# Feed-forward phase: LayerNorm statistics taken one tile earlier, and the transposes of the quantised hidden tile moved later in the chunk loop

A Trainium2 kernel in raw Bass, reviewed for correctness before it was run.

## The reference

~~~python
import numpy as np
import jax
import jax.numpy as jnp
def _softmax(x, axis=-1):
    return jax.nn.softmax(x, axis=axis)
def _gelu(x):
    return jax.nn.gelu(x, approximate=True)
def _silu(x):
    return jax.nn.silu(x)
def _sigmoid(x):
    return jax.nn.sigmoid(x)
def _layernorm(x, axis=-1, eps=1e-05):
    m = jnp.mean(x, axis=axis, keepdims=True)
    v = jnp.var(x, axis=axis, keepdims=True)
    return (x - m) / jnp.sqrt(v + eps)
def _scatter_add(tgt, idx, src, axis=0):
    return tgt.at[idx].add(src)
def _segment_sum(src, seg, n):
    return jax.ops.segment_sum(src, seg, n)
kernel_name = 'mk_xattn_ffn_d1_seqx_r2_350d89'
def setup_inputs(seed: int=0):
    np.random.seed(seed)
    _w = jnp.asarray
    def _rec_inputs():
        import jax
        import jax.numpy as jnp
        _rk = jax.random.key(seed)
        x = 7.22e-05 + 1 * jax.random.normal(jax.random.fold_in(_rk, 1), (16, 224, 512), jnp.float32)
        _lenS = 224 - jax.random.randint(jax.random.fold_in(_rk, 7), (16,), 0, max(1, 224 // 4) + 1, jnp.int32)
        _lenS2 = 750 - jax.random.randint(jax.random.fold_in(_rk, 8), (16,), 0, max(1, 750 // 4) + 1, jnp.int32)
        _ctx_768P = jax.random.normal(jax.random.fold_in(_rk, 11), (16, 16, 384), jnp.float32)
        _ctx_768c = jax.random.dirichlet(jax.random.fold_in(_rk, 511), 0.3 * jnp.ones((16,), jnp.float32), (16, 750))
        _ctx_768t = jnp.einsum('bsk,bkd->bsd', _ctx_768c, _ctx_768P)
        _ctx_768t = _ctx_768t * jax.lax.rsqrt(jnp.mean(jnp.square(_ctx_768t)) + 1e-12) * 0.953939
        ctx_768 = -0.000191848 + 0.999787 * (_ctx_768t + 0.3 * jax.random.normal(jax.random.fold_in(_rk, 611), (16, 750, 384), jnp.float32))
        return (x, ctx_768)
    x, ctx_768 = _rec_inputs()
    def _L0_xattn_setup():
        import jax, jax.numpy as jnp
        import numpy as np
        DIM_Q = 512
        DIM_KV = 384
        N_HEADS = 4
        def _split_heads(x):
            b, l, d = x.shape
            return x.reshape(b, l, N_HEADS, d // N_HEADS).transpose(0, 2, 1, 3)
        key = jax.random.key(seed)
        ks = jax.random.split(key, 7)
        b, lq, lkv = (4, 1024, 1024)
        q = jax.random.normal(ks[0], (b, lq, DIM_Q), dtype=jnp.float32)
        kv = jax.random.normal(ks[1], (b, lkv, DIM_KV), dtype=jnp.float32)
        s_q = 1.0 / np.sqrt(DIM_Q)
        s_kv = 1.0 / np.sqrt(DIM_KV)
        Wq = jax.random.normal(ks[2], (DIM_Q, DIM_Q), dtype=jnp.float32) * s_q
        Wk = jax.random.normal(ks[3], (DIM_Q, DIM_KV), dtype=jnp.float32) * s_kv
        Wv = jax.random.normal(ks[4], (DIM_Q, DIM_KV), dtype=jnp.float32) * s_kv
        Wo = jax.random.normal(ks[5], (DIM_Q, DIM_Q), dtype=jnp.float32) * s_q
        bo = jax.random.normal(ks[6], (DIM_Q,), dtype=jnp.float32) * 0.01
        return {'q': q, 'kv': kv, 'Wq': Wq, 'Wk': Wk, 'Wv': Wv, 'Wo': Wo, 'bo': bo}
    _L0_xattn_all = _L0_xattn_setup()
    _L0_xattn_in = {k: v for k, v in _L0_xattn_all.items() if k in ('Wq', 'Wk', 'Wv', 'Wo', 'bo')}
    del _L0_xattn_all
    def _L0_ffn_setup():
        import jax, jax.numpy as jnp
        import numpy as np
        EPS = 1e-05
        def act_quant(x):
            scale = 127.0 / jnp.clip(jnp.max(jnp.abs(x), axis=-1, keepdims=True), EPS, None)
            q = jnp.clip(jnp.round(x * scale), -128.0, 127.0) / scale
            return x + jax.lax.stop_gradient(q - x)
        def weight_quant(w):
            scale = 1.0 / jnp.clip(jnp.mean(jnp.abs(w)), EPS, None)
            q = jnp.clip(jnp.round(w * scale), -1.0, 1.0) / scale
            return w + jax.lax.stop_gradient(q - w)
        def bitlinear(x, w):
            return act_quant(x) @ weight_quant(w).T
        key = jax.random.key(seed)
        k1, k2, k3, k4 = jax.random.split(key, 4)
        H, I = (512, 2048)
        B, S = (4, 2048)
        init = 0.02
        x = jax.random.normal(k1, (B, S, H), dtype=jnp.float32)
        w_gate = jax.random.normal(k2, (I, H), dtype=jnp.float32) * init
        w_up = jax.random.normal(k3, (I, H), dtype=jnp.float32) * init
        w_down = jax.random.normal(k4, (H, I), dtype=jnp.float32) * init
        return {'x': x, 'w_gate': w_gate, 'w_up': w_up, 'w_down': w_down}
    _L0_ffn_all = _L0_ffn_setup()
    _L0_ffn_in = {k: v for k, v in _L0_ffn_all.items() if k in ('w_gate', 'w_up', 'w_down')}
    del _L0_ffn_all
    return {'x': x, 'ctx_768': ctx_768, 'L0_xattn_Wq': _L0_xattn_in['Wq'], 'L0_xattn_Wk': _L0_xattn_in['Wk'], 'L0_xattn_Wv': _L0_xattn_in['Wv'], 'L0_xattn_Wo': _L0_xattn_in['Wo'], 'L0_xattn_bo': _L0_xattn_in['bo'], 'L0_ffn_w_gate': _L0_ffn_in['w_gate'], 'L0_ffn_w_up': _L0_ffn_in['w_up'], 'L0_ffn_w_down': _L0_ffn_in['w_down']}
def reference(x, ctx_768, L0_xattn_Wq, L0_xattn_Wk, L0_xattn_Wv, L0_xattn_Wo, L0_xattn_bo, L0_ffn_w_gate, L0_ffn_w_up, L0_ffn_w_down):
    import jax
    import jax.numpy as jnp
    def _L0_xattn_ref(q, kv, Wq, Wk, Wv, Wo, bo):
        import jax, jax.numpy as jnp
        import numpy as np
        DIM_Q = 512
        DIM_KV = 384
        N_HEADS = 4
        def _split_heads(x):
            b, l, d = x.shape
            return x.reshape(b, l, N_HEADS, d // N_HEADS).transpose(0, 2, 1, 3)
        qp = q @ Wq.T
        kp = kv @ Wk.T
        vp = kv @ Wv.T
        qh, kh, vh = (_split_heads(qp), _split_heads(kp), _split_heads(vp))
        scale = (DIM_Q // N_HEADS) ** (-0.5)
        scores = jnp.einsum('bhqd,bhkd->bhqk', qh, kh) * scale
        attn = jax.nn.softmax(scores, axis=-1)
        ctx = jnp.einsum('bhqk,bhkd->bhqd', attn, vh)
        b, h, lq, hd = ctx.shape
        ctx = ctx.transpose(0, 2, 1, 3).reshape(b, lq, h * hd)
        return ctx @ Wo.T + bo
    def _L0_ffn_ref(x, w_gate, w_up, w_down):
        import jax, jax.numpy as jnp
        import numpy as np
        EPS = 1e-05
        def act_quant(x):
            scale = 127.0 / jnp.clip(jnp.max(jnp.abs(x), axis=-1, keepdims=True), EPS, None)
            q = jnp.clip(jnp.round(x * scale), -128.0, 127.0) / scale
            return x + jax.lax.stop_gradient(q - x)
        def weight_quant(w):
            scale = 1.0 / jnp.clip(jnp.mean(jnp.abs(w)), EPS, None)
            q = jnp.clip(jnp.round(w * scale), -1.0, 1.0) / scale
            return w + jax.lax.stop_gradient(q - w)
        def bitlinear(x, w):
            return act_quant(x) @ weight_quant(w).T
        g = bitlinear(x, w_gate)
        u = bitlinear(x, w_up)
        h = jnp.square(jax.nn.relu(g)) * u
        return bitlinear(h, w_down)
    x = x + _L0_xattn_ref(_layernorm(x, axis=-1), ctx_768, L0_xattn_Wq, L0_xattn_Wk, L0_xattn_Wv, L0_xattn_Wo, L0_xattn_bo)
    x = x + _L0_ffn_ref(_layernorm(x, axis=-1), L0_ffn_w_gate, L0_ffn_w_up, L0_ffn_w_down)
    return x
_drawn_inputs = setup_inputs
def setup_inputs(seed=0):
    import zlib
    import numpy as np
    out = dict(_drawn_inputs(seed))
    spreads = {}
    factors = {'L0_xattn_bo': 6.205}
    for name, (base, spread) in spreads.items():
        noise = np.random.default_rng([zlib.crc32(name.encode()), seed]).standard_normal(out[name].shape)
        drawn = base * np.exp(spread * noise) if base else spread * noise
        out[name] = jnp.asarray(drawn.astype(out[name].dtype))
    for name, factor in factors.items():
        out[name] = (out[name] * factor).astype(out[name].dtype)
    return out
~~~

## The kernel before

This version passed the check below.

Parts that the change does not touch are left out, as marked.

~~~python
import concourse.bass as bass
from concourse import mybir
from contextlib import ExitStack
fp32 = mybir.dt.float32
fp32r = mybir.dt.float32r
fp16 = mybir.dt.float16
bf16 = mybir.dt.bfloat16
int32 = mybir.dt.int32
int8 = mybir.dt.int8
ALU = mybir.AluOpType
ACT = mybir.ActivationFunctionType
AX = mybir.AxisListType
B, LQ, D = 16, 224, 512
LK, DC = 750, 384
H, HD = 4, 128
FF = 2048
TOK = B * LQ
QT, QR = 2, LQ // 2
KT, KR = 6, LK // 6
KD, KC = D // 128, DC // 128
BANK = 512
CA = 376
ATT_SCALE = float(HD) ** -0.5
LN_EPS = 1e-5
Q_EPS = 1e-5
QMAX = 127.0
ROUND = 1536.0
GUESS = 1597463007.0
NEWTON = 3
PIECE = 1024
PIECES = D * FF // 128 // PIECE
AT_ONCE = 4
HALF = 3 * PIECES // AT_ONCE
PIECE_AFTER = [5, 25, 28, 29]
assert 2 * HALF < B - 1 and AT_ONCE == len(PIECE_AFTER)
ORDER = [("S", 0, 0), ("S", 0, 1), ("V", 0), ("S", 1, 0), ("S", 1, 1), ("V", 1), ("V", 2),
         ("T", 0, 0), ("T", 0, 1), ("S", 2, 0), ("S", 2, 1), ("PV", 0),
# ... lines 38 to 40 left out
NEXT = ("K", "XT", "Q")
FIRST = [u for u in ORDER if u[0] in NEXT]
LAST = [u for u in ORDER if u[0] not in NEXT]
SPLIT = ("V", "T", "PV", "K", "XT", "Q")
UNITS = len(ORDER)
SPLITS = sum(u[0] in SPLIT for u in ORDER)
SLOTS = 4
VCHAIN = 6
PCHAIN = 4 * NEWTON - 1
# ... lines 50 to 68 left out
def attention(nc, x, kvT, wqT, wkT, wvT, woT, wffn, ident_d, x1_d, ternary, wmean):
    with ExitStack() as ctx:
        def sb(name, shape, dt=fp32):
            return ctx.enter_context(nc.sbuf_tensor("a_" + name, shape, dt))
        def sem(name):
            return ctx.enter_context(nc.semaphore("a_" + name))
# ... lines 75 to 114 left out
        psum = [ctx.enter_context(nc.psum_tensor(f"a_unit{i}", [128, 2 * BANK], fp32)) for i in range(SLOTS)]
# ... lines 116 to 145 left out
        WIDE = slice(BANK - CA, BANK - CA + LK)
        TR = slice(BANK - 3 * QR, BANK + 3 * QR)
# ... lines 148 to 158 left out
        def _(sp):
# ... lines 160 to 187 left out
            def batch(b, last, pieces):
                if not last:
                    sp.wait_ge(units_filled, Units(ORDER, b).filled(-1) - QT)
                    load_x(xln, b + 1, xln_in)
                load_piece(b, 0, pieces)
                if not last:
                    sp.wait_ge(kv_lo_done, b + 1)
                    load_stage(b + 1)
# ... lines 196 to 206 left out
        def _(pool):
# ... lines 208 to 232 left out
            def batch(b, last, pieces):
                for h in range(H):
                    for q in range(QT):
                        normalise(b, h, q)
                    if h == 1 and not last:
                        newton(b + 1)
                    if h == 0 and not last:
                        pool.wait_ge(units_filled, Units(ORDER, b).filled(ORDER.index(("V", 2))))
                        load_hi(b + 1)
# ... lines 242 to 265 left out
        def _(act):
# ... lines 267 to 271 left out
            def batch(units, b):
                for j, u in units:
                    if b is None and u == ("XT", 0):
                        split_weight(1)
                    if u[0] == "S":
# ... lines 277 to 292 left out
        def _(dve):
            def split_weight(i):
                n = list(weights)[i]
                dve.wait_ge(w_hi_done, i + 1)
                nc.vector.tensor_tensor(w_lo[n][:], w_stage[i % 2][:, 0:weights[n][1], :],
                                        w_hi[n][:].bitcast(fp32), ALU.subtract).then_inc(w_lo_done, 1)
            def layernorm_stats(b):
                done = [VCHAIN * b]
                def link(*instructions):
# ... lines 302 to 360 left out
            def batch(units, b, last=False, pieces=None):
                for j, u in units:
                    slot = units.slot(j)
                    if b is None and u == ("XT", 0):
                        split_weight(1)
                    if u == ("K", 2):
# ... lines 367 to 380 left out
                    else:
# ... lines 382 to 388 left out
                        ins.then_inc(lo_done, 1)
                    if j >= 2 and units.order[j - 2][0] == "S":
                        invert_sum(b, *units.order[j - 2][1:])
                    if u == ("V", 0) and not last:
                        layernorm_stats(b + 1)
                    if u == ("S", H - 1, QT - 1) and not last:
                        split_kv(b + 1)
                    if pieces and j in PIECE_AFTER:
                        use_piece(b, PIECE_AFTER.index(j), pieces)
            dve.sem_inc(x1_done, QT)
            dve.sem_inc(piece_used, 2)
            layernorm_stats(0)
            split_weight(0)
            split_kv(0)
# ... lines 403 to 408 left out
        def _(pe):
            def product(out, left, right, start, stop):
                pairs = ((left[1], right[0]), (left[0], right[1]), (left[0], right[0]))
                for n, (a, c) in enumerate(pairs):
                    last = nc.tensor.matmul(out, a, c, start=start and n == 0, stop=stop and n == 2)
                return last
            def both(hi, lo, *at):
# ... lines 416 to 467 left out
            def wait_operands(units, b, j, kind, *a):
                following = 0 if b is None else b + 1
                if kind == "K" and a[0] == 0:
                    pe.wait_ge(kv_lo_done, following + 1)
                if kind == "XT":
                    pe.wait_ge(xn_done, QT * following + a[0] + 1)
                if kind == "Q" and b is None:
                    pe.wait_ge(w_lo_done, 2)
                if kind == "O" and a[0] == 0:
                    pe.wait_ge(w_lo_done, 4)
                if kind == "Q":
                    pe.wait_ge(lo_done, units.split(("XT", QT - 1)))
                if kind == "S" and j == 0:
                    pe.wait_ge(lo_done, units.split_before)
                if kind == "T":
                    pe.wait_ge(probs_done, head_tile(b, *a))
                if kind == "PV":
                    pe.wait_ge(lo_done, units.split(("T", a[0], QT - 1)))
                if kind == "O" and a[0] == 0:
                    pe.wait_ge(lo_done, units.split(("PV", H - 1)))
            def wait_slot(units, b, j):
                if j >= SLOTS:
                    u = units.order[j - SLOTS]
                    if u[0] == "S":
                        pe.wait_ge(exp_done, head_tile(b, *u[1:]))
                    elif u[0] == "O":
                        pe.wait_ge(x1_done, QT * b + u[1] + 1 + QT)
                    else:
                        pe.wait_ge(lo_done, units.split(u))
                elif b is not None and j >= SLOTS - QT:
                    pe.wait_ge(x1_done, QT * b + j - (SLOTS - QT) + 1)
            def batch(units, b):
                for j, u in units:
                    wait_operands(units, b, j, *u)
                    wait_slot(units, b, j)
                    fill(units.slot(j), *u)
            pe.wait_ge(w_lo_done, 1)
            pe.wait_ge(const_in, 16)
            batch(Units(FIRST), None)
            pe.wait_ge(w_lo_done, 3)
            over_batches(pe, lambda b, last, _: batch(Units(LAST if last else ORDER, b), b))
TILES = TOK // 128
CHUNKS = FF // BANK
FT = FF // 128
LINKS = 17
def feed_forward(nc, x1_d, bo, ternary, wmean, ident16_d, out):
    with ExitStack() as ctx:
        def sb(name, shape, dt=fp32):
            return ctx.enter_context(nc.sbuf_tensor("f_" + name, shape, dt))
        def sem(name):
            return ctx.enter_context(nc.semaphore("f_" + name))
        def ps(name, shape, dt=fp32):
            return ctx.enter_context(nc.psum_tensor("f_" + name, shape, dt))
        w = [sb(n, [128, PIECES, PIECE], bf16) for n in ("gate", "up", "down_w")]
        gate, up, down_w = (z[:, :, :] for z in w)
        wg, wu = (z.rearrange("p (t c) n -> p t (c n)", t=KD) for z in (gate, up))
        wd = down_w.rearrange("p t (c n) -> p (t c) n", n=D)
        bias = sb("bias", [128, D])
        gate2up = sb("gate2up", [128, 1])
        down_q = sb("down_q", [128, 1])
        ident = sb("ident", [128, 128], fp16)
        xl = sb("xl", [128, D])
        xr = sb("xr", [128, D])
        stats = sb("stats", [128, 6])
        mv = sb("mv", [128, 2])
        vare, half, rstd, newt = (sb(n, [128, 1]) for n in ("vare", "half", "rstd", "newt"))
        minus_half_var = sb("minus_half_var", [128, 1])
        one_half = sb("one_half", [128, 1])
        xmax, xclip, xrec, xscale, xstep, xcube = (sb(n, [128, 1]) for n in
                                                  ("xmax", "xclip", "xrec", "xscale", "xstep", "xcube"))
        hfac = sb("hfac", [128, 2])
        hmax2 = sb("hmax2", [128, 2])
        hmax, hclip, hrec, hscale = (sb(n, [128, 1]) for n in ("hmax", "hclip", "hrec", "hscale"))
        ystep = sb("ystep", [128, 1])
        xq = sb("xq", [128, D], fp16)
        xqT = sb("xqT", [128, KD, 128], bf16)
        r = sb("r", [128, CHUNKS, BANK])
        h = sb("h", [128, FF])
        hq = sb("hq", [128, FF], fp16)
        hqT = sb("hqT", [128, FT, 128], bf16)
        gu = [ps(f"gu{i}", [128, 2, BANK]) for i in range(2)]
        hT = [ps(f"hT{i}", [128, FT // 2, 128], fp16) for i in range(2)]
        down = ps("down", [128, D])
        xT = ps("xT", [128, KD, 128], fp16)
        const_in = sem("const_in")
        wchain = sem("wchain")
        w_ready = [sem(f"w_ready{m}") for m in range(3)]
        xl_in = sem("xl_in")
        xl_biased = sem("xl_biased")
        xr_biased = sem("xr_biased")
        xr_in = sem("xr_in")
        one_half_set = sem("one_half_set")
        guess_done = sem("guess_done")
        rstd_done = sem("rstd_done")
        pchain = sem("pchain")
        vchain = sem("vchain")
        xq_done = sem("xq_done")
        xT_filled = sem("xT_filled")
        xqT_done = sem("xqT_done")
        gate_filled = sem("gate_filled")
        up_filled = sem("up_filled")
        relu_done = sem("relu_done")
        square_done = sem("square_done")
        h_done = sem("h_done")
        hscale_done = sem("hscale_done")
        hq_done = sem("hq_done")
        hT_filled = sem("hT_filled")
        hqT_done = sem("hqT_done")
        down_filled = sem("down_filled")
        y_done = sem("y_done")
        y_stored = sem("y_stored")
        block = ctx.enter_context(nc.Block())
        def over_tiles(engine, step):
            step(0, True, 2)
            with engine.Fori(1, TILES - 2) as i:
                step(i, False, 2)
            step(TILES - 2, False, 1)
            step(TILES - 1, False, 0)
        @block.sync
        def _(sp):
            def load_xl(i):
                sp.dma_start(xl[:], x1_d[bass.ds(i * 128, 128), :]).then_inc(xl_in, 16)
            def load_xr(i):
                sp.wait_ge(y_stored, 16 * i + 16)
                sp.dma_start(xr[:], x1_d[bass.ds(i * 128, 128), :]).then_inc(xr_in, 16)
            def store(i):
                sp.wait_ge(y_done, i + 2)
                sp.dma_start(out[bass.ds(i * 128, 128), :], xr[:]).then_inc(y_stored, 16)
            sp.sem_inc(y_stored, 16)
            load_xl(0)
            sp.dma_start(bias[:], bo.to_broadcast([128, D])).then_inc(const_in, 16)
            sp.dma_start(ident[:], ident16_d).then_inc(const_in, 16)
            sp.wait_ge(xq_done, 1)
            load_xl(1)
            def step(i, first, left):
                if not first:
                    load_xr(i - 1)
                if left == 2:
                    sp.wait_ge(xq_done, i + 2)
                    load_xl(i + 2)
                if not first:
                    store(i - 1)
            over_tiles(sp, step)
            load_xr(TILES - 1)
            store(TILES - 1)
            sp.wait_ge(y_stored, 16 * TILES + 16)
        @block.gpsimd
        def _(pool):
            nc.gpsimd.memset(one_half[:], 1.5).then_inc(one_half_set, 1)
            pool.wait_ge(one_half_set, 1)
            def newton(i):
                pool.wait_ge(guess_done, i + 1)
                for n in range(NEWTON):
                    steps = [lambda: nc.gpsimd.tensor_tensor(newt[:], rstd[:], rstd[:], ALU.mult),
                             lambda: nc.gpsimd.tensor_tensor(newt[:], newt[:], minus_half_var[:], ALU.mult),
                             lambda: nc.gpsimd.tensor_tensor(newt[:], newt[:], one_half[:], ALU.add),
                             lambda: nc.gpsimd.tensor_tensor(rstd[:], rstd[:], newt[:], ALU.mult)]
                    for k, s in enumerate(steps):
                        if 4 * n + k < PCHAIN:
                            s().then_inc(pchain, 1)
                            pool.wait_ge(pchain, PCHAIN * i + 4 * n + k + 1)
                        else:
                            s().then_inc(rstd_done, 1)
            def add_bias(x1, arrived, signal, i):
                pool.wait_ge(arrived, 16 * i + 16)
                nc.gpsimd.tensor_tensor(x1[:], x1[:], bias[:], ALU.add).then_inc(signal, 1)
            pool.wait_ge(const_in, 32)
            add_bias(xl, xl_in, xl_biased, 0)
            newton(0)
            add_bias(xl, xl_in, xl_biased, 1)
            def step(i, first, left):
                if left:
                    newton(i + 1)
                if not first:
                    add_bias(xr, xr_in, xr_biased, i - 1)
                if left == 2:
                    add_bias(xl, xl_in, xl_biased, i + 2)
            over_tiles(pool, step)
            add_bias(xr, xr_in, xr_biased, TILES - 1)
        @block.scalar
        def _(act):
            def copy_xT(i):
                act.wait_ge(xT_filled, i + 1)
                nc.scalar.activation(xqT[:], xT[:], ACT.Copy, bias=-ROUND).then_inc(xqT_done, 1)
            def copy_hT(i):
                for n in range(2):
                    act.wait_ge(hT_filled, 2 * i + n + 1)
                    nc.scalar.activation(hqT[:, n * FT // 2:(n + 1) * FT // 2, :], hT[n][:], ACT.Copy, bias=-ROUND)\
                        .then_inc(hqT_done, 1)
            def convert(m):
                nc.scalar.activation(w[m][:], ternary[:, m * PIECES:(m + 1) * PIECES, :], ACT.Copy)\
                    .then_inc(w_ready[m], 1)
            def quantise_h(i):
                act.wait_ge(hscale_done, i + 1)
                nc.scalar.activation(hq[:], h[:], ACT.Copy, bias=ROUND, scale=hscale[:]).then_inc(hq_done, 1)
            convert(1)
            copy_xT(0)
            def step(i, first, left):
                if not first:
                    quantise_h(i - 1)
                for c in range(CHUNKS):
                    if c == 2 and not first:
                        copy_hT(i - 1)
                    act.wait_ge(gate_filled, CHUNKS * i + c + 1)
                    if not first:
                        act.wait_ge(h_done, CHUNKS * (i - 1) + c + 1)
                    nc.scalar.activation(r[:, c, :], gu[c % 2][:, 0, :], ACT.Relu).then_inc(relu_done, 1)
                    act.wait_ge(relu_done, CHUNKS * i + c + 1)
                    nc.scalar.activation(r[:, c, :], r[:, c, :], ACT.Square).then_inc(square_done, 1)
                if left:
                    copy_xT(i + 1)
            over_tiles(act, step)
            quantise_h(TILES - 1)
            copy_hT(TILES - 1)
        @block.vector
        def _(dve):
            done = [0]
            def link(ins, sem_=wchain):
                ins.then_inc(sem_, 1)
                done[0] = done[0] + 1
                dve.wait_ge(sem_, done[0])
            def layernorm_stats(i):
                dve.wait_ge(xl_biased, i + 1)
                nc.vector.bn_stats(stats[:], xl[:]).then_inc(vchain, 1)
                done[0] = done[0] + 1
                dve.wait_ge(vchain, done[0])
                nc.vector.memset(half[:], 0.0)
                link(nc.vector.bn_aggr(mv[:], stats[:]), vchain)
                link(nc.vector.tensor_scalar(vare[:], mv[:, 1:2], LN_EPS, None, ALU.add), vchain)
                link(nc.vector.tensor_scalar(half[:].bitcast(int32), vare[:].bitcast(int32), 1, None,
                                             ALU.arith_shift_right), vchain)
                nc.vector.tensor_scalar(minus_half_var[:], vare[:], -0.5, None, ALU.mult)
                nc.vector.tensor_scalar(rstd[:].bitcast(int32), half[:].bitcast(int32), -1.0, GUESS,
                                        ALU.mult, ALU.add).then_inc(guess_done, 1)
            def quantise_x(i, odd):
                dve.wait_ge(rstd_done, i + 1)
                link(nc.vector.tensor_scalar(xl[:], xl[:], mv[:, 0:1], rstd[:], ALU.subtract, ALU.mult), vchain)
                link(nc.vector.tensor_reduce(xmax[:], xl[:], AX.X, ALU.max, apply_absolute_value=True), vchain)
                link(nc.vector.tensor_scalar(xclip[:], xmax[:], Q_EPS, None, ALU.max), vchain)
                link(nc.vector.reciprocal(xrec[:], xclip[:]), vchain)
                link(nc.vector.tensor_scalar(xscale[:], xrec[:], QMAX, None, ALU.mult), vchain)
                nc.vector.tensor_scalar(xq[:], xl[:], xscale[:], ROUND, ALU.mult, ALU.add).then_inc(xq_done, 1)
                link(nc.vector.tensor_scalar(xstep[:], xclip[:], 1.0 / QMAX, None, ALU.mult), vchain)
                link(nc.vector.tensor_scalar(xcube[:], xstep[:], xstep[:], xstep[:], ALU.mult, ALU.mult), vchain)
            link(nc.vector.tensor_scalar(gate2up[:], wmean[:, 0:1], wmean[:, 0:1], wmean[:, 1:2], ALU.mult, ALU.mult))
            link(nc.vector.tensor_scalar(down_q[:], wmean[:, 2:3], 1.0 / QMAX, None, ALU.mult))
            done[0] = 0
            nc.vector.tensor_copy(w[0][:], ternary[:, 0:PIECES, :]).then_inc(w_ready[0], 1)
            layernorm_stats(0)
            quantise_x(0, 0)
            nc.vector.tensor_copy(w[2][:], ternary[:, 2 * PIECES:, :]).then_inc(w_ready[2], 1)
            ahead = done[0]
            dve.sem_inc(y_done, 1)
            def output_step(i):
                dve.wait_ge(y_done, i + 1)
                link(nc.vector.tensor_scalar(ystep[:], hclip[:], down_q[:], None, ALU.mult), vchain)
            def residual(i):
                dve.wait_ge(down_filled, i + 1)
                dve.wait_ge(xr_biased, i + 1)
                nc.vector.scalar_tensor_tensor(xr[:], down[:], ystep[:], xr[:], ALU.mult, ALU.add)\
                    .then_inc(y_done, 1)
            def step(i, first, left):
                done[0] = ahead + (0 if first else (i - 1) * LINKS + FIRST_LINKS[0])
                start = done[0]
                if not first:
                    output_step(i - 1)
                link(nc.vector.tensor_scalar(hfac[:, 0:1], xcube[:], gate2up[:], None, ALU.mult), vchain)
                if left:
                    layernorm_stats(i + 1)
                for c in range(CHUNKS):
                    if c == 2 and left:
                        quantise_x(i + 1, None)
                    dve.wait_ge(square_done, CHUNKS * i + c + 1)
                    dve.wait_ge(up_filled, CHUNKS * i + c + 1)
                    nc.vector.tensor_tensor(h[:, c * BANK:(c + 1) * BANK], gu[c % 2][:, 1, :], r[:, c, :],
                                            ALU.mult).then_inc(h_done, 1)
                    if c >= CHUNKS - 2:
                        dve.wait_ge(h_done, CHUNKS * i + c + 1)
                        part = h[:, :(c + 1) * BANK] if c == CHUNKS - 2 else h[:, c * BANK:]
                        at = c - (CHUNKS - 2)
                        ins = nc.vector.tensor_reduce(hmax2[:, at:at + 1], part, AX.X, ALU.max,
                                                      apply_absolute_value=True)
                link(ins, vchain)
                link(nc.vector.tensor_reduce(hmax[:], hmax2[:], AX.X, ALU.max), vchain)
                link(nc.vector.tensor_scalar(hclip[:], hmax[:], hfac[:, 0:1], Q_EPS, ALU.mult, ALU.max), vchain)
                link(nc.vector.reciprocal(hrec[:], hclip[:]), vchain)
                nc.vector.tensor_scalar(hscale[:], hrec[:], hfac[:, 0:1], QMAX, ALU.mult, ALU.mult)\
                    .then_inc(hscale_done, 1)
                if not first:
                    residual(i - 1)
                return done[0] - start
            FIRST_LINKS = [0]
            FIRST_LINKS[0] = step(0, True, 2)
            assert FIRST_LINKS[0] + 1 == LINKS, FIRST_LINKS
            with dve.Fori(1, TILES - 2) as i:
                step(i, False, 2)
            step(TILES - 2, False, 1)
            step(TILES - 1, False, 0)
            output_step(TILES - 1)
            residual(TILES - 1)
        @block.tensor
        def _(pe):
            def transpose_x(i):
                pe.wait_ge(xq_done, i + 1)
                for k in range(KD):
                    last = nc.tensor.transpose(xT[:, k, :], xq[:, k * 128:(k + 1) * 128], ident[:])
                last.then_inc(xT_filled, 1)
            def transpose_h(i):
                pe.wait_ge(hq_done, i + 1)
                for n in range(2):
                    for t in range(FT // 2):
                        at = (n * FT // 2 + t) * 128
                        last = nc.tensor.transpose(hT[n][:, t, :], hq[:, at:at + 128], ident[:])
                    last.then_inc(hT_filled, 1)
            def down_half(i, n):
                pe.wait_ge(hqT_done, 2 * i + n + 1)
                if n == 0:
                    pe.wait_ge(y_done, i + 1)
                for t in range(n * FT // 2, (n + 1) * FT // 2):
                    last = nc.tensor.matmul(down[:], hqT[:, t, :], wd[:, t, :], start=t == 0, stop=t == FT - 1)
                if n == 1:
                    last.then_inc(down_filled, 1)
            pe.wait_ge(const_in, 32)
            transpose_x(0)
            for m in range(3):
                pe.wait_ge(w_ready[m], 1)
            def step(i, first, left):
                pe.wait_ge(xqT_done, i + 1)
                for c in range(CHUNKS):
                    if c == 2 and not first:
                        transpose_h(i - 1)
                    for n, (side, used, filled) in enumerate(((wg, relu_done, gate_filled),
                                                              (wu, h_done, up_filled))):
                        if not first or c >= 2:
                            pe.wait_ge(used, CHUNKS * i + c - 1)
                        for k in range(KD):
                            ins = nc.tensor.matmul(gu[c % 2][:, n, :], xqT[:, k, :],
                                                   side[:, k, c * BANK:(c + 1) * BANK],
                                                   start=k == 0, stop=k == KD - 1)
                        ins.then_inc(filled, 1)
                if not first:
                    down_half(i - 1, 0)
                if left:
                    transpose_x(i + 1)
                if not first:
                    down_half(i - 1, 1)
            over_tiles(pe, step)
            transpose_h(TILES - 1)
            down_half(TILES - 1, 0)
            down_half(TILES - 1, 1)
def kernel(x, ctx_768, L0_xattn_Wq, L0_xattn_Wk, L0_xattn_Wv, L0_xattn_Wo, L0_xattn_bo,
           L0_ffn_w_gate, L0_ffn_w_up, L0_ffn_w_down):
    import numpy as np
    import concourse.bacc as bacc
    from concourse.bass_utils import run_bass_kernel_spmd
    def pieces(a):
        a = np.asarray(a).T
        a = a.reshape(a.shape[0] // 128, 128, a.shape[1]).transpose(1, 0, 2)
        return a.reshape(128, PIECES, PIECE).transpose(1, 0, 2)
    def turned(a):
        return np.ascontiguousarray(np.asarray(a).T)
    nc = bacc.Bacc("TRN2", target_bir_lowering=False, num_devices=1)
    arrays = {
        "in_x": np.ascontiguousarray(np.asarray(x)).reshape(TOK, D),
        "in_kvT": np.ascontiguousarray(np.transpose(np.asarray(ctx_768), (0, 2, 1))),
        "in_wqT": turned(L0_xattn_Wq), "in_wkT": turned(L0_xattn_Wk),
        "in_wvT": turned(L0_xattn_Wv), "in_woT": turned(L0_xattn_Wo),
        "in_bo": np.ascontiguousarray(np.asarray(L0_xattn_bo)).reshape(1, D),
        "in_wffn": np.concatenate([pieces(w) for w in (L0_ffn_w_gate, L0_ffn_w_up, L0_ffn_w_down)]),
        "in_ident": np.eye(128, dtype=np.float32), "in_ident16": np.eye(128, dtype=np.float16),
    }
    t = {n: nc.dram_tensor(n, a.shape, mybir.dt.from_np(a.dtype), kind="ExternalInput").ap()
         for n, a in arrays.items()}
    x1 = nc.dram_tensor("x1", (TOK, D), fp32, kind="Internal").ap()
    out = nc.dram_tensor("out_y", (TOK, D), fp32, kind="ExternalOutput").ap()
    with ExitStack() as ctx:
        ternary = ctx.enter_context(nc.sbuf_tensor("ternary", [128, 3 * PIECES, PIECE], int8))
        wmean = ctx.enter_context(nc.sbuf_tensor("wmean", [128, 3], fp32))
        attention(nc, t["in_x"], t["in_kvT"], t["in_wqT"], t["in_wkT"], t["in_wvT"], t["in_woT"], t["in_wffn"],
                  t["in_ident"], x1, ternary, wmean)
        feed_forward(nc, x1, t["in_bo"], ternary, wmean, t["in_ident16"], out)
    r = run_bass_kernel_spmd(nc, [arrays], core_ids=[0])
    return r.results[0]["out_y"].reshape(B, LQ, D)
~~~

## The change

The change reorders work in the feed-forward pipeline to hide latency. The LayerNorm statistics of a tile, and the Newton iteration on GpSimd that follows them, now start a whole step ahead: tile 1 in the prologue, tile i + 2 at the end of step i, right after `hscale` is published. The Vector engine then starts each step without the statistics ahead of the gate/up products. The transposes of the previous tile's quantised hidden values, and their copies out of PSUM, move from chunk 2 to the last chunk so that TensorE waits less for `hq`.

~~~diff
--- before.py
+++ after.py
@@ -665,9 +665,9 @@
             def step(i, first, left):
                 if not first:
                     quantise_h(i - 1)
                 for c in range(CHUNKS):
-                    if c == 2 and not first:
+                    if c == CHUNKS - 1 and not first:
                         copy_hT(i - 1)
                     act.wait_ge(gate_filled, CHUNKS * i + c + 1)
                     if not first:
                         act.wait_ge(h_done, CHUNKS * (i - 1) + c + 1)
@@ -715,8 +715,9 @@
             nc.vector.tensor_copy(w[0][:], ternary[:, 0:PIECES, :]).then_inc(w_ready[0], 1)
             layernorm_stats(0)
             quantise_x(0, 0)
             nc.vector.tensor_copy(w[2][:], ternary[:, 2 * PIECES:, :]).then_inc(w_ready[2], 1)
+            layernorm_stats(1)
             ahead = done[0]
             dve.sem_inc(y_done, 1)
             def output_step(i):
                 dve.wait_ge(y_done, i + 1)
@@ -731,10 +732,8 @@
                 start = done[0]
                 if not first:
                     output_step(i - 1)
                 link(nc.vector.tensor_scalar(hfac[:, 0:1], xcube[:], gate2up[:], None, ALU.mult), vchain)
-                if left:
-                    layernorm_stats(i + 1)
                 for c in range(CHUNKS):
                     if c == 2 and left:
                         quantise_x(i + 1, None)
                     dve.wait_ge(square_done, CHUNKS * i + c + 1)
@@ -752,8 +751,10 @@
                 link(nc.vector.tensor_scalar(hclip[:], hmax[:], hfac[:, 0:1], Q_EPS, ALU.mult, ALU.max), vchain)
                 link(nc.vector.reciprocal(hrec[:], hclip[:]), vchain)
                 nc.vector.tensor_scalar(hscale[:], hrec[:], hfac[:, 0:1], QMAX, ALU.mult, ALU.mult)\
                     .then_inc(hscale_done, 1)
+                if left == 2:
+                    layernorm_stats(i + 2)
                 if not first:
                     residual(i - 1)
                 return done[0] - start
             FIRST_LINKS = [0]
@@ -793,9 +794,9 @@
                 pe.wait_ge(w_ready[m], 1)
             def step(i, first, left):
                 pe.wait_ge(xqT_done, i + 1)
                 for c in range(CHUNKS):
-                    if c == 2 and not first:
+                    if c == CHUNKS - 1 and not first:
                         transpose_h(i - 1)
                     for n, (side, used, filled) in enumerate(((wg, relu_done, gate_filled),
                                                               (wu, h_done, up_filled))):
                         if not first or c >= 2:
~~~

## The check

The check is the build for the chip, then a run in the instruction-level simulator with its race detector on. The run must end, and the outputs must be finite and agree with the reference within bounds. The ways it can end:

A. it passes
B. a data race: two accesses to the same memory (SBUF, PSUM or DRAM) that nothing orders, a PSUM bank conflict among them
C. a semaphore race: a wait that different increments can meet, or an increment or clear that is not ordered with a wait and can change what the wait sees
D. deadlock or hang: instructions wait on each other for ever, whether the build finds the cycle, the simulator stops, or the run times out
E. NaN or inf turns up in an output or on the way
F. wrong values: finite, but they differ from the reference by more than the check allows
G. a read of memory that was never written or still holds another tile's data, or an access out of bounds
H. the build refuses the kernel: no space, an operand or instruction that the hardware rules do not allow, or a check of the builder such as low-precision accumulation
I. the chip stops the program with an error

## The review, before the run

Constants: TOK = 3584, so TILES = 28 and CHUNKS = 4. `over_tiles` runs step 0 (left 2), steps 1..25 in the loop (left 2), step 26 (left 1) and step 27 (left 0).

**Moved transposes.** `transpose_h(i-1)` and `copy_hT(i-1)` both move to c == 3, so PE and ACT still agree on order.
- `hq`: `quantise_h(i)` waits on `hscale_done`. That follows DVE's chunk 3, which waits on `up_filled` 4i+4, which PE issues after `transpose_h(i-1)`. Safe.
- `hT`: `transpose_h(i)` waits on `hq_done` i+1, which ACT issues after `copy_hT(i-1)`. Safe.
- `hqT`: `copy_hT(i-1)` waits on `hT_filled`, which PE issues after `down_half(i-2, 1)`. Safe.
- No cycle: PE chunk 3 needs only `relu_done` and `h_done` of 4i+2, and ACT reaches both before its copy.
- PSUM: 4 + 2 + 1 + 1 = 8 banks, unchanged.

**Earlier statistics, data side.**
- `xl`: `load_xl(i+2)` waits on `xq_done` i+2, which the last reader in `quantise_x(i+1)` increments. `layernorm_stats(i+2)` waits on `xl_biased` i+3. Safe.
- `rstd` and `minus_half_var`: `quantise_x(i+1)` has already waited on `rstd_done` i+2, so GpSimd is finished before DVE overwrites them. `mv` was read by a linked instruction. Safe.
- Prologue: tile 1 needs `xl_biased` 2, reached after `load_xl(1)`, which needs only `xq_done` 1. Safe.
- `newton(i+1)` finds `guess_done` i+2 from the previous step. The last statistics call, for tile 27, is in step 25. Safe.
- Waiting on `xl_biased` i+3 before `residual(i-1)` makes no cycle. GpSimd needs `xr` of tile i-1, whose load needs only the store of tile i-2, hence `residual(i-2)` from the previous step.

**The `vchain` count.** This place deserves the least trust. Every DVE link waits for an absolute value, and each step recomputes its base:
`done[0] = ahead + (0 if first else (i - 1) * LINKS + FIRST_LINKS[0])`.
This assumes that every step before i, other than step 0, makes exactly LINKS = 17 increments.

`layernorm_stats` makes 4 increments and `quantise_x` makes 7. The output step and `hfac` make 1 each, and the maximum/reciprocal tail makes 4.
- Prologue: 4 + 7 + 4, so `ahead` = 15 (it was 11).
- Step 0: 1 + 7 + 4 + 4 = 16. `assert FIRST_LINKS[0] + 1 == LINKS` still holds, so the build raises nothing.
- Steps 1..25: 1 + 1 + 7 + 4 + 4 = 17 each.
- Step 26 has left == 1. The old guard `if left:` gave it the statistics, for 17. The new guard `if left == 2:` drops them while `quantise_x(27)` stays, for 1 + 1 + 7 + 4 = 13.

On entry to step 26, the base is 15 + 25·17 + 16 = 456 and the semaphore is 15 + 16 + 25·17 = 456. They agree. Step 26 leaves the semaphore at 469.

On entry to step 27, the base is 15 + 26·17 + 16 = 473. `output_step(26)` issues its `ystep` instruction, which raises `vchain` to 470, and `link` then waits for 474. Only DVE increments `vchain`, and DVE is the engine waiting, so the wait can never be met.

Before the change the base on entry to step 27 was 11 + 16 + 26·17 = 469, equal to the real count. The total of increments has not changed; four of them moved out of step 26 into the prologue, and `ahead` now counts them. Nothing corrects the base for a 13-link step.

DVE stops, tiles 26 and 27 never get their residual, and SP waits for ever on `y_done`. The earlier tiles show no race or wrong value that would come first. Arithmetic, dtypes and shapes are unchanged.

Chances: A 2%, B 2%, C 2%, D 91%, E 0.5%, F 1%, G 0.5%, H 0.5%, I 0.5%.

Forecast: D.

## The result

The version deadlocked.

~~~text
DeadlockException: Deadlock detected!
simulate(): machine quiescent with 44 timeline(s) still parked — deadlock:
  core 0 I-4037: parked on SemWait { wait: SyncWait { sync_type: semaphore, id: 158, ant_name: Some("f_y_done"), wait_mode: sem_ge_imm, wait_value: Some(28), wait_reg: None }, receive_overhead_ns: 0 }
  core 0 I-4204: parked on SemWait { wait: SyncWait { sync_type: semaphore, id: 139, ant_name: Some("f_xr_in"), wait_mode: sem_ge_imm, wait_value: Some(448), wait_reg: None }, receive_overhead_ns: 35 }
  core 0 I-4339: parked on SemWait { wait: SyncWait { sync_type: semaphore, id: 155, ant_name: Some("f_hT_filled"), wait_mode: sem_ge_imm, wait_value: Some(53), wait_reg: None }, receive_overhead_ns: 8 }
  core 0 I-4341: parked on DeviceAcquire { device: Engine { engine: Activation, component: WAIT_STAGE }, role: OTHER, parts: DeviceParts { mask: 65535, mode: 0 } }
  core 0 I-4343: parked on DeviceAcquire { device: Engine { engine: Activation, component: WAIT_STAGE }, role: OTHER, parts: DeviceParts { mask: 65535, mode: 0 } }
  core 0 I-4626: parked on SemWait { wait: SyncWait { sync_type: semaphore, id: 144, ant_name: Some("f_vchain"), wait_mode: sem_ge_imm, wait_value: Some(474), wait_reg: None }, receive_overhead_ns: 7 }
  core 0 I-4629: parked on DeviceAcquire { device: Engine { engine: DVE, component: WAIT_STAGE }, role: OTHER, parts: DeviceParts { mask: 65535, mode: 0 } }
  core 0 I-4932: parked on DeviceAcquire { device: Engine { engine: PE, component: WAIT_STAGE }, role: OTHER, parts: DeviceParts { mask: 65535, mode: 0 } }
  core 0 I-4932: parked on SemWait { wait: SyncWait { sync_type: semaphore, id: 152, ant_name: Some("f_h_done"), wait_mode: sem_ge_imm, wait_value: Some(109), wait_reg: None }, receive_overhead_ns: 29 }
  core 0 I-4933: parked on DeviceAcquire { device: Engine { engine: PE, component: WAIT_STAGE }, role: OTHER, parts: DeviceParts { mask: 65535, mode: 0 } }
  core 0 I-4934: parked on DeviceAcquire { device: Engine { engine: PE, component: WAIT_STAGE }, role: OTHER, parts: DeviceParts { mask: 65535, mode: 0 } }
  core 0 I-4935: parked on DeviceAcquire { device: Engine { engine: PE, component: WAIT_STAGE }, role: OTHER, parts: DeviceParts { mask: 65535, mode: 0 } }
  core 0 I-4937: parked on DeviceAcquire { device: Engine { engine: PE, component: WAIT_STAGE }, role: OTHER, parts: DeviceParts { mask: 65535, mode: 0 } }
  core 0 I-4938: parked on DeviceAcquire { device: Engine { engine: PE, component: WAIT_STAGE }, role: OTHER, parts: DeviceParts { mask: 65535, mode: 0 } }
[cut]
~~~

## The repair

A later version passed the same check. Against the failing version:

~~~diff
--- before.py
+++ after.py
@@ -503,18 +503,19 @@
                     fill(units.slot(j), *u)
             pe.wait_ge(w_lo_done, 1)
             pe.wait_ge(const_in, 16)
             batch(Units(FIRST), None)
             pe.wait_ge(w_lo_done, 3)
             over_batches(pe, lambda b, last, _: batch(Units(LAST if last else ORDER, b), b))
 TILES = TOK // 128
 CHUNKS = FF // BANK
 FT = FF // 128
+STATS_LINKS = 4
 LINKS = 17
 def feed_forward(nc, x1_d, bo, ternary, wmean, ident16_d, out):
     with ExitStack() as ctx:
         def sb(name, shape, dt=fp32):
             return ctx.enter_context(nc.sbuf_tensor("f_" + name, shape, dt))
         def sem(name):
             return ctx.enter_context(nc.semaphore("f_" + name))
         def ps(name, shape, dt=fp32):
             return ctx.enter_context(nc.psum_tensor("f_" + name, shape, dt))
@@ -651,39 +652,43 @@
                 nc.scalar.activation(xqT[:], xT[:], ACT.Copy, bias=-ROUND).then_inc(xqT_done, 1)
             def copy_hT(i):
                 for n in range(2):
                     act.wait_ge(hT_filled, 2 * i + n + 1)
                     nc.scalar.activation(hqT[:, n * FT // 2:(n + 1) * FT // 2, :], hT[n][:], ACT.Copy, bias=-ROUND)\
                         .then_inc(hqT_done, 1)
             def convert(m):
                 nc.scalar.activation(w[m][:], ternary[:, m * PIECES:(m + 1) * PIECES, :], ACT.Copy)\
                     .then_inc(w_ready[m], 1)
-            def quantise_h(i):
-                act.wait_ge(hscale_done, i + 1)
-                nc.scalar.activation(hq[:], h[:], ACT.Copy, bias=ROUND, scale=hscale[:]).then_inc(hq_done, 1)
+            def quantise_h(i, n):
+                if n == 0:
+                    act.wait_ge(hscale_done, i + 1)
+                half_h = slice(n * FF // 2, (n + 1) * FF // 2)
+                nc.scalar.activation(hq[:, half_h], h[:, half_h], ACT.Copy, bias=ROUND, scale=hscale[:])\
+                    .then_inc(hq_done, 1)
             convert(1)
             copy_xT(0)
             def step(i, first, left):
-                if not first:
-                    quantise_h(i - 1)
                 for c in range(CHUNKS):
+                    if c < 2 and not first:
+                        quantise_h(i - 1, c)
                     if c == CHUNKS - 1 and not first:
                         copy_hT(i - 1)
                     act.wait_ge(gate_filled, CHUNKS * i + c + 1)
                     if not first:
                         act.wait_ge(h_done, CHUNKS * (i - 1) + c + 1)
                     nc.scalar.activation(r[:, c, :], gu[c % 2][:, 0, :], ACT.Relu).then_inc(relu_done, 1)
                     act.wait_ge(relu_done, CHUNKS * i + c + 1)
                     nc.scalar.activation(r[:, c, :], r[:, c, :], ACT.Square).then_inc(square_done, 1)
                 if left:
                     copy_xT(i + 1)
             over_tiles(act, step)
-            quantise_h(TILES - 1)
+            for n in range(2):
+                quantise_h(TILES - 1, n)
             copy_hT(TILES - 1)
         @block.vector
         def _(dve):
             done = [0]
             def link(ins, sem_=wchain):
                 ins.then_inc(sem_, 1)
                 done[0] = done[0] + 1
                 dve.wait_ge(sem_, done[0])
             def layernorm_stats(i):
@@ -723,18 +728,20 @@
                 dve.wait_ge(y_done, i + 1)
                 link(nc.vector.tensor_scalar(ystep[:], hclip[:], down_q[:], None, ALU.mult), vchain)
             def residual(i):
                 dve.wait_ge(down_filled, i + 1)
                 dve.wait_ge(xr_biased, i + 1)
                 nc.vector.scalar_tensor_tensor(xr[:], down[:], ystep[:], xr[:], ALU.mult, ALU.add)\
                     .then_inc(y_done, 1)
             def step(i, first, left):
                 done[0] = ahead + (0 if first else (i - 1) * LINKS + FIRST_LINKS[0])
+                if left == 0:
+                    done[0] -= STATS_LINKS
                 start = done[0]
                 if not first:
                     output_step(i - 1)
                 link(nc.vector.tensor_scalar(hfac[:, 0:1], xcube[:], gate2up[:], None, ALU.mult), vchain)
                 for c in range(CHUNKS):
                     if c == 2 and left:
                         quantise_x(i + 1, None)
                     dve.wait_ge(square_done, CHUNKS * i + c + 1)
                     dve.wait_ge(up_filled, CHUNKS * i + c + 1)
@@ -768,20 +775,20 @@
             residual(TILES - 1)
         @block.tensor
         def _(pe):
             def transpose_x(i):
                 pe.wait_ge(xq_done, i + 1)
                 for k in range(KD):
                     last = nc.tensor.transpose(xT[:, k, :], xq[:, k * 128:(k + 1) * 128], ident[:])
                 last.then_inc(xT_filled, 1)
             def transpose_h(i):
-                pe.wait_ge(hq_done, i + 1)
                 for n in range(2):
+                    pe.wait_ge(hq_done, 2 * i + n + 1)
                     for t in range(FT // 2):
                         at = (n * FT // 2 + t) * 128
                         last = nc.tensor.transpose(hT[n][:, t, :], hq[:, at:at + 128], ident[:])
                     last.then_inc(hT_filled, 1)
             def down_half(i, n):
                 pe.wait_ge(hqT_done, 2 * i + n + 1)
                 if n == 0:
                     pe.wait_ge(y_done, i + 1)
                 for t in range(n * FT // 2, (n + 1) * FT // 2):
~~~

## Which parts matter

Each of these was run through the same check:

- only the part of the repair at lines 512 to 512 (from `LINKS = 17`) of the failing version: deadlocked, as before
- only the part of the repair at lines 777 to 779 (from `pe.wait_ge(hq_done, i + 1)`) of the failing version: deadlocked, as before
- the repair without its part at lines 732 to 732 (from `start = done[0]`) of the failing version: deadlocked, as before
- the repair without its part at lines 777 to 779 (from `pe.wait_ge(hq_done, i + 1)`) of the failing version: failed with a data race ("RaceCondition: Single-core race (core 0) / READ(f_hq) without proper synchronization with prior op WRITE(f_hq) which is Activation instruction #499, but this READ is only synchronized with Activation instructions through #498. / Prior Instruction I-4250 : ACT Activation out=[dt.float16@f_hq_set+1024:[[2048, 128], [1, 1024]]] in=[dt.float32@f_h_set+1024:[[2048, 128], [1, 1024]], 1536, dt.float32@f_hscale_set:[[1, 128], [1, 1]], 0] func=ActivationFunctionType.Copy  update:S[f_hq_done]++1")

## Why

**The lines.** Every Vector-engine `link` on `vchain` waits for an absolute value of it. Each step recomputes its starting value by `done[0] = ahead + (0 if first else (i - 1) * LINKS + FIRST_LINKS[0])`. That is right only if every earlier step, apart from step 0, makes LINKS = 17 increments.

The change replaced `if left: layernorm_stats(i + 1)` by `if left == 2: layernorm_stats(i + 2)`. It also put `layernorm_stats(1)` into the prologue, before `ahead = done[0]`. The total number of increments stays the same, but four of them leave step 26, the only step with `left` equal to 1.

**The count.** `layernorm_stats` raises `vchain` 4 times and `quantise_x` 7 times. `output_step` and the `hfac` link raise it once each, and the tail 4 times.
- Prologue: 4 + 7 + 4 = 15, so `ahead` is 15.
- Step 0: 1 + 7 + 4 + 4 = 16. The assert compares 16 + 1 with 17 and passes.
- Steps 1 to 25: 17 each, so step 26 starts at 456, which equals its base.
- Step 26: 1 + 1 + 7 + 4 = 13, so the semaphore ends at 469.
- Step 27: the base is 15 + 26·17 + 16 = 473.

**The block.** In step 27 the waiter comes first: the `link` in `output_step(26)` raises `vchain` to 470 and waits for 474. The increments still missing stand after it in the same Vector stream: `hfac` (471), the second `hmax2` reduction (472), `hmax` (473) and `hclip` (474). No other engine raises `vchain`, so the Vector engine waits for itself. The tool shows `f_vchain` with `wait_value: Some(474)`.

The other parked waits follow from this:
- `f_h_done` 109 is 4·27 + 2 − 1, TensorE at chunk 2 of step 27. It needs the Vector engine's chunk 0 of that step.
- `f_hT_filled` 53 is 2·26 + 0 + 1, the Scalar engine in `copy_hT(26)`. It needs `transpose_h(26)`, which TensorE has at chunk 3.
- `f_y_done` 28 is `store(26)`, which needs `residual(26)` at the end of step 27.
- `f_xr_in` 448 is `add_bias` for tile 27. It needs `load_xr(27)`, which SP issues after `store(26)`.

**The repair.** `if left == 0: done[0] -= STATS_LINKS` lowers the base of step 27 from 473 to 469, the true count. `STATS_LINKS = 4` only supplies the number. This cures the fault: each wait again matches the increment just before it. The repair without the subtraction still deadlocks, and the added constant alone changes nothing.

The halved `quantise_h` and the wait `2 * i + n + 1` in `transpose_h` have nothing to do with the count. They belong together. With two `hq_done` increments per tile, the old wait of `i + 1` for i = 0 is met after the first half. The run without the new wait accordingly shows a race on `f_hq` from element 1024, the second half.

The new wait alone also deadlocked, but that run decides little. With one increment per tile, `transpose_h(0)` would already wait for `hq_done` 2 in step 1, before `quantise_h(1)` can run. This is a count; the printed result says only that it deadlocked.

**Not settled.** The constant and the subtraction alone, with whole-tile `quantise_h` kept, were not run. By the `vchain` counts they would clear this deadlock.

## On a chip

By the code, a chip would stop here too: the Vector engine waits for a value that only its own later instructions could bring. The Trainium skill's "Debugging Trainium Hangs" names unsatisfiable semaphore waits as a cause of kernel hangs, which end in an execution timeout. No chip run is shown.

## The review in hindsight

The review was right in letter and cause. The deciding step was counting `vchain` for each value of `left` instead of trusting the assert: "Step 26 has left == 1", then 13 increments against an assumed 17. Its 470 and 474 follow from the printed code, and the tool printed the 474. It also saw why the assert stays silent: step 0 still makes 16 links, and the assert looks at no other step.

One side remark was loose. On the moved transposes it wrote "PE chunk 3 needs only `relu_done` and `h_done` of 4i+2, and ACT reaches both before its copy". The Scalar engine increments `relu_done`, but `.then_inc(h_done, 1)` sits on the Vector engine's `tensor_tensor`. The absence of a cycle there depends on the Vector engine moving, and in the failing run TensorE was indeed parked on `h_done`. The forecast did not rest on that line.

## What to carry to other kernels

Where waits use absolute counts computed from a fixed number of increments per trip, recount every kind of trip whenever work moves between trips, the peeled last ones above all. An unchanged total and a passing assert on the first trip do not show that the later bases are right. When one operation is split into two with an increment each, check every wait on that semaphore against the new count; here the old wait left the second half unordered and raced.
